# Retiming of the layer-norm statistics and normalisation slots in the pipelined attention stage

A Trainium2 kernel in raw Bass, reviewed for correctness before it was run.

## The reference

~~~python
import numpy as np
import jax
import jax.numpy as jnp
def _softmax(x, axis=-1):
    return jax.nn.softmax(x, axis=axis)
def _gelu(x):
    return jax.nn.gelu(x, approximate=True)
def _silu(x):
    return jax.nn.silu(x)
def _sigmoid(x):
    return jax.nn.sigmoid(x)
def _layernorm(x, axis=-1, eps=1e-05):
    m = jnp.mean(x, axis=axis, keepdims=True)
    v = jnp.var(x, axis=axis, keepdims=True)
    return (x - m) / jnp.sqrt(v + eps)
def _scatter_add(tgt, idx, src, axis=0):
    return tgt.at[idx].add(src)
def _segment_sum(src, seg, n):
    return jax.ops.segment_sum(src, seg, n)
kernel_name = 'mk_decoder_postln_d1_seqx_r4_689a29'
def setup_inputs(seed: int=0):
    np.random.seed(seed)
    _w = jnp.asarray
    def _rec_inputs():
        import jax
        import jax.numpy as jnp
        _rk = jax.random.key(seed)
        x = -0.0002928 + 1 * jax.random.normal(jax.random.fold_in(_rk, 1), (8, 256, 512), jnp.float32)
        _lenS = 256 - jax.random.randint(jax.random.fold_in(_rk, 7), (8,), 0, max(1, 256 // 4) + 1, jnp.int32)
        _lenS2 = 256 - jax.random.randint(jax.random.fold_in(_rk, 8), (8,), 0, max(1, 256 // 4) + 1, jnp.int32)
        fside_S2_0 = -0.00337071 + 1.01897 * jax.random.normal(jax.random.fold_in(_rk, 11), (256,), jnp.float32)
        _ctx_2048P = jax.random.normal(jax.random.fold_in(_rk, 12), (8, 16, 512), jnp.float32)
        _ctx_2048c = jax.random.dirichlet(jax.random.fold_in(_rk, 512), 0.3 * jnp.ones((16,), jnp.float32), (8, 256))
        _ctx_2048t = jnp.einsum('bsk,bkd->bsd', _ctx_2048c, _ctx_2048P)
        _ctx_2048t = _ctx_2048t * jax.lax.rsqrt(jnp.mean(jnp.square(_ctx_2048t)) + 1e-12) * 0.953939
        ctx_2048 = 0.000675642 + 1.00031 * (_ctx_2048t + 0.3 * jax.random.normal(jax.random.fold_in(_rk, 612), (8, 256, 512), jnp.float32))
        return (x, fside_S2_0, ctx_2048)
    x, fside_S2_0, ctx_2048 = _rec_inputs()
    def _L0_attn_setup():
        import jax, jax.numpy as jnp
        import numpy as np
        D_MODEL = 512
        NUM_HEADS = 16
        HEAD_DIM = D_MODEL // NUM_HEADS
        LAYER_IDX = 0
        NUM_LAYERS = 13
        REINIT_LAMBDA = 0.8
        def _heads(t, B, S):
            return t.reshape(B, S, NUM_HEADS, HEAD_DIM).transpose(0, 2, 1, 3)
        key = jax.random.key(seed)
        ks = jax.random.split(key, 8)
        B, S = (2, 512)
        x = jax.random.normal(ks[0], (B, S, D_MODEL), dtype=jnp.float32)
        init = 1.0 / np.sqrt(D_MODEL)
        def w(k):
            return jax.random.uniform(k, (D_MODEL, D_MODEL), dtype=jnp.float32, minval=-init, maxval=init)
        lam_init = REINIT_LAMBDA * ((LAYER_IDX + 1) / NUM_LAYERS)
        return {'x': x, 'q1_w': w(ks[1]), 'k1_w': w(ks[2]), 'q2_w': w(ks[3]), 'k2_w': w(ks[4]), 'v_w': w(ks[5]), 'o_w': w(ks[6]), 'lambda_param': jnp.full((NUM_HEADS,), lam_init, dtype=jnp.float32)}
    _L0_attn_all = _L0_attn_setup()
    _L0_attn_in = {k: v for k, v in _L0_attn_all.items() if k in ('q1_w', 'k1_w', 'q2_w', 'k2_w', 'v_w', 'o_w', 'lambda_param')}
    del _L0_attn_all
    def _L0_xattn_setup():
        import jax, jax.numpy as jnp
        import numpy as np
        key = jax.random.key(seed)
        ks = jax.random.split(key, 5)
        B, D, L, NH = (2, 256, 512, 8)
        H = D // NH
        return {'v': jax.random.normal(ks[0], (B, D, L), jnp.float32), 'k': jax.random.normal(ks[1], (H, L), jnp.float32) * 0.1, 'bias': jax.random.normal(ks[2], (D,), jnp.float32), 'x1': jax.random.normal(ks[3], (B, D, L), jnp.float32), 'x2': jax.random.normal(ks[4], (B, D, L), jnp.float32), 'num_heads': NH}
    _L0_xattn_all = _L0_xattn_setup()
    _L0_xattn_in = {k: v for k, v in _L0_xattn_all.items() if k in ('k',)}
    del _L0_xattn_all
    def _L0_ffn_setup():
        import jax, jax.numpy as jnp
        import numpy as np
        D_MODEL = 512
        HIDDEN = int(2 * D_MODEL * 4 / 3)
        def ternary_quant(w):
            s = jnp.mean(jnp.abs(w))
            q = jnp.clip(jnp.round(w / s), -1.0, 1.0) * s
            return w + jax.lax.stop_gradient(q - w)
        key = jax.random.key(seed)
        k0, k1, k2, k3 = jax.random.split(key, 4)
        x = jax.random.normal(k0, (4, 1024, D_MODEL), dtype=jnp.float32)
        std_in = 1.0 / np.sqrt(D_MODEL)
        std_h = 1.0 / np.sqrt(HIDDEN)
        w1 = jax.random.uniform(k1, (HIDDEN, D_MODEL), jnp.float32, -std_in, std_in)
        w3 = jax.random.uniform(k2, (HIDDEN, D_MODEL), jnp.float32, -std_in, std_in)
        w2 = jax.random.uniform(k3, (D_MODEL, HIDDEN), jnp.float32, -std_h, std_h)
        return {'x': x, 'w1': w1, 'w3': w3, 'w2': w2}
    _L0_ffn_all = _L0_ffn_setup()
    _L0_ffn_in = {k: v for k, v in _L0_ffn_all.items() if k in ('w1', 'w3', 'w2')}
    del _L0_ffn_all
    return {'x': x, 'fside_S2_0': fside_S2_0, 'ctx_2048': ctx_2048, 'L0_attn_q1_w': _L0_attn_in['q1_w'], 'L0_attn_k1_w': _L0_attn_in['k1_w'], 'L0_attn_q2_w': _L0_attn_in['q2_w'], 'L0_attn_k2_w': _L0_attn_in['k2_w'], 'L0_attn_v_w': _L0_attn_in['v_w'], 'L0_attn_o_w': _L0_attn_in['o_w'], 'L0_attn_lambda_param': _L0_attn_in['lambda_param'], 'L0_xattn_k': _L0_xattn_in['k'], 'L0_ffn_w1': _L0_ffn_in['w1'], 'L0_ffn_w3': _L0_ffn_in['w3'], 'L0_ffn_w2': _L0_ffn_in['w2']}
def reference(x, fside_S2_0, ctx_2048, L0_attn_q1_w, L0_attn_k1_w, L0_attn_q2_w, L0_attn_k2_w, L0_attn_v_w, L0_attn_o_w, L0_attn_lambda_param, L0_xattn_k, L0_ffn_w1, L0_ffn_w3, L0_ffn_w2):
    import jax
    import jax.numpy as jnp
    def _L0_attn_ref(x, q1_w, k1_w, q2_w, k2_w, v_w, o_w, lambda_param):
        import jax, jax.numpy as jnp
        import numpy as np
        D_MODEL = 512
        NUM_HEADS = 16
        HEAD_DIM = D_MODEL // NUM_HEADS
        LAYER_IDX = 0
        NUM_LAYERS = 13
        REINIT_LAMBDA = 0.8
        def _heads(t, B, S):
            return t.reshape(B, S, NUM_HEADS, HEAD_DIM).transpose(0, 2, 1, 3)
        B, S, _ = x.shape
        q1 = _heads(x @ q1_w.T, B, S)
        k1 = _heads(x @ k1_w.T, B, S)
        q2 = _heads(x @ q2_w.T, B, S)
        k2 = _heads(x @ k2_w.T, B, S)
        v = _heads(x @ v_w.T, B, S)
        scale = jnp.sqrt(jnp.float32(HEAD_DIM))
        attn1 = jax.nn.softmax(jnp.einsum('bhqd,bhkd->bhqk', q1, k1) / scale, axis=-1)
        attn2 = jax.nn.softmax(jnp.einsum('bhqd,bhkd->bhqk', q2, k2) / scale, axis=-1)
        lam = lambda_param.reshape(1, NUM_HEADS, 1, 1)
        out = jnp.einsum('bhqk,bhkd->bhqd', attn1 - lam * attn2, v)
        out = out.transpose(0, 2, 1, 3).reshape(B, S, D_MODEL)
        return out @ o_w.T
    def _L0_xattn_ref(v, k, bias, x1, x2, num_heads):
        import jax, jax.numpy as jnp
        import numpy as np
        B, D, L = v.shape
        H = D // num_heads
        fft_size = 2 * L
        vr = v.reshape(B, H, num_heads, L)
        x1r = x1.reshape(B, H, num_heads, L)
        x2r = x2.reshape(B, H, num_heads, L)
        kv = vr[:, :, :, None, :] * x2r[:, :, None, :, :]
        k_f = jnp.fft.rfft(k.astype(jnp.float32), n=fft_size)
        y = jnp.fft.irfft(jnp.fft.rfft(kv, n=fft_size) * k_f[None, :, None, None, :], n=fft_size)[..., :L]
        skip = bias.astype(jnp.float32).reshape(H, num_heads)[None, :, :, None, None]
        y = y + kv * skip
        out = jnp.einsum('bhijl,bhil->bhjl', y, x1r)
        return out.reshape(B, D, L)
    def _L0_ffn_ref(x, w1, w3, w2):
        import jax, jax.numpy as jnp
        import numpy as np
        D_MODEL = 512
        HIDDEN = int(2 * D_MODEL * 4 / 3)
        def ternary_quant(w):
            s = jnp.mean(jnp.abs(w))
            q = jnp.clip(jnp.round(w / s), -1.0, 1.0) * s
            return w + jax.lax.stop_gradient(q - w)
        w1q = ternary_quant(w1)
        w3q = ternary_quant(w3)
        w2q = ternary_quant(w2)
        h1 = jnp.einsum('bsd,hd->bsh', x, w1q)
        h3 = jnp.einsum('bsd,hd->bsh', x, w3q)
        g = jax.nn.silu(h1) * h3
        return jnp.einsum('bsh,dh->bsd', g, w2q)
    x = _layernorm(x + _L0_attn_ref(x, L0_attn_q1_w, L0_attn_k1_w, L0_attn_q2_w, L0_attn_k2_w, L0_attn_v_w, L0_attn_o_w, L0_attn_lambda_param), axis=-1)
    x = _layernorm(x + _L0_xattn_ref(x, L0_xattn_k, fside_S2_0, ctx_2048, ctx_2048, 8), axis=-1)
    x = _layernorm(x + _L0_ffn_ref(x, L0_ffn_w1, L0_ffn_w3, L0_ffn_w2), axis=-1)
    return x
_drawn_inputs = setup_inputs
def setup_inputs(seed=0):
    import zlib
    import numpy as np
    out = dict(_drawn_inputs(seed))
    spreads = {'L0_attn_lambda_param': (0.0615384615957737, 0.6)}
    factors = {'L0_attn_q1_w': 5.916, 'L0_attn_k1_w': 5.494, 'L0_attn_q2_w': 8.0, 'L0_attn_k2_w': 8.0}
    for name, (base, spread) in spreads.items():
        noise = np.random.default_rng([zlib.crc32(name.encode()), seed]).standard_normal(out[name].shape)
        drawn = base * np.exp(spread * noise) if base else spread * noise
        out[name] = jnp.asarray(drawn.astype(out[name].dtype))
    for name, factor in factors.items():
        out[name] = (out[name] * factor).astype(out[name].dtype)
    return out
~~~

## The kernel before

This version passed the check below.

Parts that the change does not touch are left out, as marked.

~~~python
from contextlib import ExitStack
import numpy as np
import concourse.bass as bass
from concourse import mybir
F32 = mybir.dt.float32
F16 = mybir.dt.float16
I32 = mybir.dt.int32
ALU = mybir.AluOpType
ACT = mybir.ActivationFunctionType
AX = mybir.AxisListType.X
RMAX = bass.bass_isa.ReduceOp.max
RADD = bass.bass_isa.ReduceOp.add
ds = bass.ds
P = 128
B, S, D = 8, 256, 512
H, HD = 16, 32
KC = D // P
SB = S // P
PER_BLK = P // HD
NBLK = H // PER_BLK
FILTERS, CH = 32, 8
CUT = 2
NEAR = (KC - CUT) * P
HID = 1365
HC = -(-HID // P)
WCOLS = KC * HC * P
EPS = 1e-5
EXP_MASK = 0x7F800000
RSQRT_SEED = 1597463007.0
Y2_SCALE = 1024.0
G_SCALE = 2.0 ** -24
CX, CQ1, CK1, CQ2, CK2, CV, CO, CK, CLAM = range(9)
NMAX = 9
def wait(eng, sem, value):
    if not (isinstance(value, int) and value <= 0):
        eng.wait_ge(sem, value)
def wait_alone(eng, sem, value, passed):
    if not (isinstance(value, int) and value <= 0):
        eng.wait_ge(sem, value)
        if not isinstance(value, int):
            eng.sem_inc(passed, 1)
class Chain:
    def __init__(self, eng, sem, base=0, passed=None):
        self.eng, self.sem, self.base, self.passed, self.n = eng, sem, base, passed, 0
    def then(self, ins):
        self.n += 1
        ins.then_inc(self.sem, 1)
        wait_alone(self.eng, self.sem, self.base + self.n, self.passed)
RSQRT_STEPS = 1 + 1 + 3 * 4
def rsqrt(chain, eng, out, var, tmp, which=slice(None)):
    safe, square = (x[:, which] for x in tmp)
    chain.then(eng.tensor_scalar(safe, var, EPS, None, ALU.add))
    chain.then(eng.tensor_scalar(out.bitcast(I32), safe.bitcast(I32), -0.5, RSQRT_SEED, ALU.mult, ALU.add))
    for _ in range(3):
        chain.then(eng.tensor_tensor(square, out, out, ALU.mult))
        chain.then(eng.tensor_tensor(square, square, safe, ALU.mult))
        chain.then(eng.tensor_scalar(square, square, -0.5, 1.5, ALU.mult, ALU.add))
        chain.then(eng.tensor_tensor(out, out, square, ALU.mult))
EARLY = 4
X_PIECES = 4
X_PART = KC * S // 2
def x_part(k):
    return slice(k * X_PART, (k + 1) * X_PART)
def weight_hi(act, t, staged, i):
    act.activation(t["w"](0, i), staged, ACT.Copy, scale=t["scale"][:, CQ1 + i:CQ1 + i + 1]).then_inc(t["w_hi_ready"], 1)
def weight_lo(dve, t, staged, i):
    dve.wait_ge(t["w_hi_ready"], i + 1)
    dve.scalar_tensor_tensor(out=t["w"](1, i), in0=staged, scalar=t["scale"][:, CQ1 + i:CQ1 + i + 1],
                             in1=t["w"](0, i), op0=ALU.mult, op1=ALU.subtract).then_inc(t["w_lo_ready"], 1)
def prepare(nc, t, d):
    with ExitStack() as ctx:
        sb = lambda name, shape, dt: ctx.enter_context(nc.sbuf_tensor(name, shape, dt))
        sem = lambda name: ctx.enter_context(nc.semaphore(name))
        w_stage = sb("w_stage", [P, EARLY, KC * D], F32)
        staged = lambda i: w_stage[:, i, :] if i < EARLY else t["late_stage"](i)
        x_stage = sb("x_stage", [P, B * KC * S], F32)
        filt = sb("filt", [FILTERS, D + P], F32)
        filt_halves = sb("filt_halves", [FILTERS, 2, D + P], F16)
        filt_whole = sb("filt_whole", [FILTERS, NEAR + P], F32)
        lam = sb("lam", [P, H], F32)
        part_max = sb("part_max", [P, NMAX], F32)
        x_max = sb("x_max", [P, X_PIECES], F32)
        maxima = sb("maxima", [P, NMAX], F32)
        pow2 = sb("pow2", [P, NMAX], F32)
        tmp = sb("prep_tmp", [P, 4], F32)
        w_loaded = [sem(f"w_loaded{i}") for i in range(6)]
        x_loaded = [sem(f"x_all_loaded{k}") for k in range(X_PIECES)]
        x_piece = lambda k: slice(k * (B * KC * S // X_PIECES), (k + 1) * (B * KC * S // X_PIECES))
        filt_loaded, lam_loaded = sem("filt_loaded"), sem("lam_loaded")
        max_ready, all_max, scaled = sem("max_ready"), sem("all_max"), sem("scales_ready")
        prep_chain = sem("prep_chain")
        w_hi_ready = t["w_hi_ready"]
        filt_hi_ready, filt_lo_ready, filt_stored = sem("filt_hi_ready"), sem("filt_lo_ready"), sem("filt_stored")
        filt_whole_ready = sem("filt_whole_ready")
        ident_zero, ident_ready = sem("ident_zero"), sem("ident_ready")
        block = ctx.enter_context(nc.Block())
        @block.sync
        def _(sp):
            sp.dma_start(filt[:], d["filt"]).then_inc(filt_loaded, 16)
            sp.dma_start(lam[:], d["lam"].rearrange("(o h) -> o h", o=1).broadcast_to([P, H])).then_inc(lam_loaded, 16)
            for k in range(X_PIECES):
                sp.dma_start(x_stage[:, x_piece(k)], d["xT"][:, x_piece(k)]).then_inc(x_loaded[k], 16)
            for i in range(6):
                sp.dma_start(staged(i), d["wproj"][:, i, :]).then_inc(w_loaded[i], 16)
            sp.wait_ge(filt_hi_ready, 1)
            sp.wait_ge(filt_lo_ready, 1)
            sp.dma_start(d["filt_halves"].rearrange("a f n -> f a n"), filt_halves[:]).then_inc(filt_stored, 16)
            sp.wait_ge(filt_whole_ready, 1)
            sp.dma_start(d["filt_whole"], filt_whole[:]).then_inc(filt_stored, 16)
            sp.wait_ge(filt_stored, 32)
        @block.gpsimd
        def _(pool):
            pool.memset(t["ident"][:], 0.0).then_inc(ident_zero, 1)
            pool.wait_ge(ident_zero, 1)
            pool.affine_select(out=t["ident"][:], in_=t["ident"][:], compare_op=ALU.not_equal, fill=1.0, base=0,
                               pattern=[[-1, P]], channel_multiplier=1).then_inc(ident_ready, 1)
            pool.wait_ge(max_ready, 1)
            pool.partition_all_reduce(maxima[:], part_max[:], P, RMAX).then_inc(all_max, 1)
            pool.wait_ge(ident_ready, 1)
        @block.scalar
        def _(act):
            act.wait_ge(scaled, 1)
            for k in range(2):
                act.activation(t["x_hi"][:, 0, x_part(k)], x_stage[:, x_part(k)], ACT.Copy, scale=t["scale"][:, CX:CX + 1]).then_inc(t["x_hi_ready"], 1)
            act.activation(filt_halves[:, 0, :], filt[:], ACT.Copy, scale=t["scale"][0:FILTERS, CK:CK + 1]).then_inc(filt_hi_ready, 1)
            act.activation(filt_whole[:], filt[:, 0:NEAR + P], ACT.Copy, scale=t["scale"][0:FILTERS, CK:CK + 1]).then_inc(filt_whole_ready, 1)
            for i in range(EARLY):
                weight_hi(act, t, staged(i), i)
        @block.vector
        def _(dve):
            ch = Chain(dve, prep_chain)
            ch.then(dve.memset(part_max[:], 0.0))
            dve.wait_ge(filt_loaded, 16)
            ch.then(dve.tensor_reduce(part_max[0:FILTERS, CK:CK + 1], filt[:], AX, ALU.max, apply_absolute_value=True))
            dve.wait_ge(lam_loaded, 16)
            ch.then(dve.tensor_reduce(part_max[:, CLAM:CLAM + 1], lam[:], AX, ALU.max, apply_absolute_value=True))
            ch.then(dve.tensor_scalar(part_max[:, CLAM:CLAM + 1], part_max[:, CLAM:CLAM + 1], 1.0, None, ALU.add))
            for k in range(X_PIECES):
                dve.wait_ge(x_loaded[k], 16)
                ch.then(dve.tensor_reduce(x_max[:, k:k + 1], x_stage[:, x_piece(k)], AX, ALU.max, apply_absolute_value=True))
            ch.then(dve.tensor_reduce(part_max[:, CX:CX + 1], x_max[:], AX, ALU.max))
            for i in range(6):
                dve.wait_ge(w_loaded[i], 16)
                ch.then(dve.tensor_reduce(part_max[:, CQ1 + i:CQ1 + i + 1], staged(i), AX, ALU.max, apply_absolute_value=True))
            dve.nop().then_inc(max_ready, 1)
            dve.wait_ge(all_max, 1)
            ch.then(dve.tensor_scalar(maxima[:], maxima[:], 1e-30, None, ALU.max))
            ch.then(dve.tensor_scalar(pow2[:].bitcast(I32), maxima[:].bitcast(I32), EXP_MASK, None, ALU.bitwise_and))
            ch.then(dve.reciprocal(t["scale"][:], pow2[:]))
            ch.then(dve.tensor_scalar(t["scale"][:, CX:CO + 1], t["scale"][:, CX:CO + 1], 4.0, None, ALU.mult))
            ch.then(dve.tensor_scalar(t["scale"][:, CK:CK + 1], t["scale"][:, CK:CK + 1], 8192.0, None, ALU.mult))
            ch.then(dve.tensor_scalar(t["scale"][:, CLAM:CLAM + 1], t["scale"][:, CLAM:CLAM + 1], 0.5, None, ALU.mult))
            dve.nop().then_inc(scaled, 1)
            ch.then(dve.reciprocal(t["unscale"][:], t["scale"][:]))
            un = t["unscale"]
            ch.then(dve.tensor_tensor(tmp[:, 0:1], un[:, CX:CX + 1], un[:, CX:CX + 1], ALU.mult))
            ch.then(dve.tensor_tensor(tmp[:, 2:3], un[:, CQ1:CQ1 + 1], un[:, CK1:CK1 + 1], ALU.mult))
            ch.then(dve.tensor_tensor(tmp[:, 3:4], un[:, CQ2:CQ2 + 1], un[:, CK2:CK2 + 1], ALU.mult))
            ch.then(dve.tensor_scalar(t["score_scale"][:], tmp[:, 2:4], tmp[:, 0:1], float(HD) ** -0.5, ALU.mult, ALU.mult))
            ch.then(dve.tensor_tensor(tmp[:, 1:2], un[:, CX:CX + 1], un[:, CLAM:CLAM + 1], ALU.mult))
            ch.then(dve.tensor_tensor(tmp[:, 2:3], un[:, CV:CV + 1], un[:, CO:CO + 1], ALU.mult))
            ch.then(dve.tensor_tensor(t["attn_unscale"][:], tmp[:, 1:2], tmp[:, 2:3], ALU.mult))
            ch.then(dve.memset(t["mix_factor"][:, :, 0], 1.0))
            ch.then(dve.tensor_scalar(t["mix_factor"][:, :, 0], t["mix_factor"][:, :, 0], t["scale"][:, CLAM:CLAM + 1], None, ALU.mult))
            ch.then(dve.tensor_scalar(t["mix_factor"][:, :, 1], lam[:], t["scale"][:, CLAM:CLAM + 1], -1.0, ALU.mult, ALU.mult))
            ch.then(dve.tensor_scalar(t["neg_score_scale"][:], t["score_scale"][:], -1.0, None, ALU.mult))
            for k in range(2):
                dve.wait_ge(t["x_hi_ready"], k + 1)
                dve.scalar_tensor_tensor(out=t["x_lo"][:, 0, x_part(k)], in0=x_stage[:, x_part(k)], scalar=t["scale"][:, CX:CX + 1],
                                         in1=t["x_hi"][:, 0, x_part(k)], op0=ALU.mult, op1=ALU.subtract).then_inc(t["x_lo_ready"], 1)
            dve.wait_ge(filt_hi_ready, 1)
            dve.scalar_tensor_tensor(out=filt_halves[:, 1, :], in0=filt[:], scalar=t["scale"][0:FILTERS, CK:CK + 1],
                                     in1=filt_halves[:, 0, :], op0=ALU.mult, op1=ALU.subtract).then_inc(filt_lo_ready, 1)
            for i in range(EARLY):
                weight_lo(dve, t, staged(i), i)
COEF_LAG, MIX_LAG, TR_LAG, PV_LAG, O_LO_LAG = 1, 2, 3, 4, 5
O_SLOTS, RESID_SLOTS, STATS_SLOTS, Y1_SLOTS, YT_SLOTS = (5, 7), (6, 8), (7, 9), (11, 12), (13, 15)
V_SLOTS = (9, 11)
SUM_SLOTS = (10, 12, 14)
X_HI_SLOTS, X_LO_SLOTS = (11, 13), (13, 15)
LATE_HI_SLOTS, LATE_LO_SLOTS = (2, 6), (3, 7)
CTX_SLOTS = (3, 5, 7, 10)
CHUNK = WCOLS // B
TOEP_FILTERS = 8
TOEP_PARTS = 3 * FILTERS // TOEP_FILTERS
PAIRS = 2 * NBLK
COPIES = PER_BLK * 3
def attention(nc, t, d):
    with ExitStack() as ctx:
        sb = lambda name, shape, dt: ctx.enter_context(nc.sbuf_tensor(name, shape, dt))
        sem = lambda name: ctx.enter_context(nc.semaphore(name))
        w_hi, w_lo, ident = 0, 1, t["ident"]
        w4 = lambda half, i: t["w"](half, i).rearrange("p (c n) -> p c n", c=KC)
        xT = sb("xT", [P, 2, KC * S], F32)
        x_hi, x_lo = t["x_hi"], t["x_lo"]
        qk = sb("qk", [P, 2, 4, 2, S], F16)
        stack = sb("stack", [3 * HD, 2, NBLK, PER_BLK, 2, S], F16)
        v = sb("v", [P, 2, SB, D], F32)
        row_max = sb("row_max", [P, 2, 2, SB], F32)
        neg_bias = sb("neg_bias", [P, 2, 2, SB], F32)
        probs = t["probs"]
        sums = sb("sums", [P, 4, 2, SB], F32)
        inv = sb("inv", [P, 4, 2, SB], F32)
        coef = sb("coef", [P, 4, 2, SB], F32)
        scaled2 = sb("scaled2", [P, 2, SB, S], F32)
        mixed = sb("mixed", [P, 2, SB, S], F32)
        mixedT = sb("mixedT", [P, 2, SB, S], F32)
        o_hi = sb("o_hi", [P, NBLK, S], F16)
        o_lo = sb("o_lo", [P, NBLK, S], F16)
        x_rows = sb("x_rows", [P, SB, D], F32)
        resid = sb("resid", [P, SB, D], F32)
        stats = sb("stats", [P, SB, 6], F32)
        moments = sb("moments", [P, SB, 2], F32)
        rstd = sb("rstd", [P, SB], F32)
        nt = [sb(f"newton{k}", [P, SB], F32) for k in range(2)]
        y1 = sb("y1", [P, 2, SB, D], F32)
        w_chunk = sb("w_chunk", [P, 3, CHUNK], F32)
        ps_s = ctx.enter_context(nc.psum_tensor("ps_s", [P, 4, SB, S], F32))
        ps_t = ctx.enter_context(nc.psum_tensor("ps_t", [P, SB, S], F32))
        ps_o = ctx.enter_context(nc.psum_tensor("ps_o", [P, 512], F32))
        ps_p = ctx.enter_context(nc.psum_tensor("ps_p", [P, 2, S], F32))
        ps_g = ctx.enter_context(nc.psum_tensor("ps_g", [P, 512], F32))
        xT_loaded, rows_loaded, chunk_loaded, y1_stored = sem("xT_loaded"), sem("rows_loaded"), sem("chunk_loaded"), sem("y1_stored")
        chunk_summed = sem("chunk_summed")
        x_hi_ready, x_lo_ready = t["x_hi_ready"], t["x_lo_ready"]
        qk_done, qk_hi, qk_lo, stacked = sem("qk_done"), sem("qk_hi"), sem("qk_lo"), sem("stacked")
        v_done, v_ready = sem("v_done"), sem("v_ready")
        scores_done, max_done, bias_ready, exp_done = sem("scores_done"), sem("max_done"), sem("bias_ready"), sem("exp_done")
        inv_done, coef_ready, scaled2_ready, mix_done = sem("inv_done"), sem("coef_ready"), sem("scaled2_ready"), sem("mix_done")
        tr_done, mixedT_ready, pv_done, o_hi_ready, o_lo_ready = (
            sem("tr_done"), sem("mixedT_ready"), sem("pv_done"), sem("o_hi_ready"), sem("o_lo_ready"))
        proj_done, resid_done, stats_done, moments_done = sem("proj_done"), sem("resid_done"), sem("stats_done"), sem("moments_done")
        rstd_chain, y1_ready, yT_done, yT_ready = sem("rstd_chain"), sem("y1_ready"), sem("yT_done"), sem("yT_ready")
        ctx_loaded = [sem(f"ctx_loaded{c}") for c in range(KC)]
        cmax_chain, cmax_ready, call_max_ready, ctx_scale_ready = sem("cmax_chain"), sem("cmax_ready"), sem("call_max_ready"), sem("ctx_scale_ready")
        ctx_chunk = lambda c: t["ctx_T"][:, c * B:c * B + B, :]
        passed = sem("passed_attention")
        block = ctx.enter_context(nc.Block())
        def pair_sum(slot, now):
            return ps_p if now["attend"] else ps_s[:, slot // 2 % 4]
        PREPARE, FIRST, FULL, LAST, DRAIN = (
            dict(project=p, attend=a, close=c) for p, a, c in
            ((True, False, False), (True, True, False), (True, True, True), (False, True, True), (False, False, True)))
        def steps(eng, step):
            step(-1, 1, PREPARE, None)
            step(0, 0, FIRST, PREPARE)
            with eng.Fori(1, B - 2, 2) as b:
                step(b, 1, FULL, FIRST)
                step(b + 1, 0, FULL, FULL)
            step(B - 1, 1, LAST, FULL)
            step(B, 0, DRAIN, LAST)
        def lagging(b, par, slot, lag, now):
            if slot >= lag:
                return (b, slot - lag, par) if now["attend"] else None
            return (b - 1, slot - lag + H, 1 - par) if now["close"] else None
        @block.sync
        def _(sp):
            def step(b, par, now, before):
                n, m = b + 1, b - 1
                if now["project"]:
                    wait_alone(sp, x_hi_ready, n * 2, passed)
                    wait_alone(sp, x_lo_ready, n * 2, passed)
                    wait_alone(sp, xT_loaded, 16 * n, passed)
                    sp.dma_start(xT[:, par, :], d["xT"][:, ds((n + 1) * (KC * S), KC * S)]).then_inc(xT_loaded, 16)
                    wait_alone(sp, chunk_summed, n * 3, passed)
                    sp.dma_start(w_chunk[:], d["wffn"][:, :, ds(n * CHUNK, CHUNK)]).then_inc(chunk_loaded, 16)
                if now == LAST:
                    sp.wait_ge(qk_done, B * PAIRS)
                    sp.wait_ge(v_done, B * SB)
                    for c in range(KC):
                        sp.dma_start(ctx_chunk(c), d["ctxT"][:, c * B:c * B + B, :]).then_inc(ctx_loaded[c], 16)
                for blk in range(NBLK):
                    if now["attend"] and blk == 2:
                        wait_alone(sp, resid_done, b * SB, passed)
                        sp.dma_start(x_rows[:].rearrange("p (o s) n -> p o s n", o=1),
                                     d["x"][ds(b, 1)].rearrange("o (s p) n -> p o s n", p=P)).then_inc(rows_loaded, 16)
                    if now["close"] and blk == 3:
                        wait_alone(sp, y1_ready, (m + 1) * SB, passed)
                        sp.dma_start(d["y1_rows"][ds(m, 1)].rearrange("o (s p) n -> p o s n", p=P),
                                     y1[:, 1 - par, :, :].rearrange("p (o s) n -> p o s n", o=1)).then_inc(y1_stored, 16)
                        wait_alone(sp, y1_stored, 16 * (m + 1), passed)
                    if now["project"]:
                        wait_alone(sp, qk_lo, n * PAIRS + 2 * blk + 2, passed)
                        if now["attend"]:
                            wait_alone(sp, scores_done, b * H + 4 * blk + 4, passed)
                        wait_alone(sp, stacked, (n * NBLK + blk) * COPIES * 16, passed)
                        for j in range(PER_BLK):
                            for row, halves in enumerate((slice(0, 3, 2), slice(0, 4, 3), slice(1, 3))):
                                sp.dma_start(stack[HD * row:HD * row + HD, :, blk, j, :, :],
                                             qk[HD * j:HD * j + HD, blk % 2, halves, :, :]).then_inc(stacked, 16)
            steps(sp, step)
        @block.tensor
        def _(pe):
            def freed(b, now, kind, k):
                n, m = b + 1, b - 1
                if k == 1:
                    s, value = {"o": (resid_done, m * SB + 1), "v": (v_ready, n * SB + 1), "yT": (yT_ready, m * 2 + 1)}[kind]
                elif kind == "o":
                    s, value = yT_ready, m * 2
                elif kind == "v" and now["close"]:
                    s, value = resid_done, (m + 1) * SB
                elif now["project"]:
                    s, value = v_ready, (n + (kind == "yT")) * SB
                else:
                    s, value = resid_done, (m + 1) * SB
                wait(pe, s, value)
            def step(b, par, now, before):
                n, m = b + 1, b - 1
                if now["project"]:
                    pe.wait_ge(x_lo_ready, (n + 1) * 2)
                for slot in range(H):
                    if now["attend"]:
                        blk, j = slot // PER_BLK, slot % PER_BLK
                        if j == 0:
                            pe.wait_ge(stacked, (b * NBLK + blk + 1) * COPIES * 16)
                        wait(pe, exp_done, b * H + slot - 1)
                        for w in range(2):
                            for s in range(SB):
                                ins = pe.matmul(ps_s[:, 2 * (slot % 2) + w, s, :], stack[:, 0, blk, j, w, s * P:s * P + P],
                                                stack[:, 1, blk, j, w, :], start=True, stop=True)
                        ins.then_inc(scores_done, 1)
                    if now["project"] and slot % 2 == 0:
                        blk, w_at = slot // 4, slot % 4
                        wait(pe, qk_lo, n * PAIRS + slot // 2 if now["attend"] else slot // 2 - 3)
                        for i in range(2):
                            for c in range(KC):
                                for k, (w, x) in enumerate(((w_hi, x_hi), (w_hi, x_lo), (w_lo, x_hi))):
                                    ins = pe.matmul(pair_sum(slot, now)[:, i, :], w4(w, w_at + i)[:, c, blk * P:blk * P + P],
                                                    x[:, 1 - par, c * S:c * S + S], start=(c == 0 and k == 0), stop=(c == KC - 1 and k == 2))
                        ins.then_inc(qk_done, 1)
                    if now["project"] and slot in V_SLOTS:
                        s = V_SLOTS.index(slot)
                        if before is None:
                            pe.wait_ge(t["w_lo_ready"], 5)
                        freed(b, now, "v", s)
                        for c in range(KC):
                            for k, (x, w) in enumerate(((x_hi, w_hi), (x_lo, w_hi), (x_hi, w_lo))):
                                ins = pe.matmul(ps_g[:], x[:, 1 - par, c * S + s * P:c * S + s * P + P], w4(w, 4)[:, c, :],
                                                start=(c == 0 and k == 0), stop=(c == KC - 1 and k == 2))
                        ins.then_inc(v_done, 1)
                    if now["close"] and slot in O_SLOTS:
                        s = O_SLOTS.index(slot)
                        pe.wait_ge(o_lo_ready, (m + 1) * NBLK)
                        freed(b, now, "o", s)
                        for c in range(KC):
                            for k, (o, w) in enumerate(((o_hi, w_hi), (o_lo, w_hi), (o_hi, w_lo))):
                                ins = pe.matmul(ps_g[:], o[:, c, s * P:s * P + P], w4(w, 5)[:, c, :],
                                                start=(c == 0 and k == 0), stop=(c == KC - 1 and k == 2))
                        ins.then_inc(proj_done, 1)
                    if now["close"] and slot in YT_SLOTS:
                        k = YT_SLOTS.index(slot)
                        pe.wait_ge(y1_ready, (m + 1) * SB)
                        freed(b, now, "yT", k)
                        for c in range(2):
                            for s in range(SB):
                                ins = pe.matmul(ps_g[:, c * S + s * P:c * S + s * P + P],
                                                y1[:, 1 - par, s, (2 * k + c) * P:(2 * k + c + 1) * P], ident[:],
                                                start=True, stop=True, is_transpose=True, skip_group_check=True)
                        ins.then_inc(yT_done, 1)
                    if (at := lagging(b, par, slot, TR_LAG, now)) is not None:
                        q, h, _ = at
                        pe.wait_ge(mix_done, q * H + h + 1)
                        wait(pe, mixedT_ready, q * H + h)
                        for kb in range(SB):
                            for s in range(SB):
                                ins = pe.matmul(ps_t[:, kb, s * P:s * P + P], mixed[:, h % 2, s, kb * P:kb * P + P], ident[:],
                                                start=True, stop=True, is_transpose=True, skip_group_check=True)
                        ins.then_inc(tr_done, 1)
                    if (at := lagging(b, par, slot, PV_LAG, now)) is not None:
                        q, h, qp = at
                        blk, j = h // PER_BLK, h % PER_BLK
                        if h == 0:
                            pe.wait_ge(v_ready, (q + 1) * SB)
                        if j == 0:
                            wait(pe, o_lo_ready, q * NBLK + blk)
                        pe.wait_ge(mixedT_ready, q * H + h + 1)
                        for kb in range(SB):
# ... lines 378 to 386 left out
        def _(act):
# ... lines 388 to 406 left out
            def step(b, par, now, before):
                n, m = b + 1, b - 1
                for slot in range(H):
# ... lines 410 to 437 left out
                    if now["project"] and slot in V_SLOTS:
# ... lines 439 to 441 left out
                        act.copy(v[:, 1 - par, s, :], ps_g[:]).then_inc(v_ready, 1)
                    if now["close"] and slot in YT_SLOTS:
                        k = YT_SLOTS.index(slot)
                        act.wait_ge(yT_done, m * 2 + k + 1)
                        act.copy(t["y1T"][:, 2 * k:2 * k + 2, ds(m, 1), :],
# ... lines 447 to 458 left out
        def _(pool):
            def step(b, par, now, before):
                m = b - 1
                for slot in range(H):
                    if (at := lagging(b, par, slot, COEF_LAG, now)) is not None:
# ... lines 464 to 466 left out
                        pool.tensor_tensor(scaled2[:, h % 2], probs[:, h % 4, 1], coef[:, h % 4, 1].unsqueeze(2).broadcast_to([P, SB, S]),
                                           ALU.mult).then_inc(scaled2_ready, 1)
                    if now["close"] and slot == STATS_SLOTS[-1]:
                        wait_alone(pool, moments_done, (m + 1) * SB, passed)
                        rsqrt(Chain(pool, rstd_chain, m * RSQRT_STEPS, passed), pool, rstd[:], moments[:, :, 1], nt)
# ... lines 472 to 475 left out
        def _(dve):
# ... lines 477 to 485 left out
            def step(b, par, now, before):
                n, m = b + 1, b - 1
                for slot in range(H):
# ... lines 489 to 522 left out
                    if (at := lagging(b, par, slot, O_LO_LAG, now)) is not None and at[1] % PER_BLK == PER_BLK - 1:
# ... lines 524 to 526 left out
                        dve.tensor_tensor(o_lo[:, blk, :], ps_o[:, 0:S], o_hi[:, blk, :], ALU.subtract).then_inc(o_lo_ready, 1)
                    if now["close"] and slot in STATS_SLOTS:
                        s = STATS_SLOTS.index(slot)
                        dve.wait_ge(resid_done, m * SB + s + 1)
                        dve.bn_stats(stats[:, s, :], resid[:, s, :]).then_inc(stats_done, 1)
                    if now["close"] and slot in RESID_SLOTS:
                        s = RESID_SLOTS.index(slot)
                        dve.wait_ge(proj_done, m * SB + s + 1)
                        if s == 0:
# ... lines 536 to 540 left out
                    if now["project"] and slot in SUM_SLOTS:
                        k = SUM_SLOTS.index(slot)
                        dve.wait_ge(chunk_loaded, (n + 1) * 16)
                        dve.tensor_reduce(t["w_sums"][:, ds(n, 1), k:k + 1], w_chunk[:, k:k + 1, :].unsqueeze(1), AX, ALU.add,
                                          apply_absolute_value=True).then_inc(chunk_summed, 1)
                    if now["close"] and slot in STATS_SLOTS:
                        s = STATS_SLOTS.index(slot)
                        wait_alone(dve, stats_done, m * SB + s + 1, passed)
                        dve.bn_aggr(moments[:, s, :], stats[:, s, :]).then_inc(moments_done, 1)
                    if now["close"] and slot in Y1_SLOTS:
                        s = Y1_SLOTS.index(slot)
                        dve.wait_ge(rstd_chain, (m + 1) * RSQRT_STEPS)
                        if isinstance(b, int):
# ... lines 554 to 580 left out
FW = WCOLS // FILTERS
GROUPS = KC * B
def convolution(nc, t, d):
    with ExitStack() as ctx:
        sb = lambda name, shape, dt: ctx.enter_context(nc.sbuf_tensor(name, shape, dt))
        sem = lambda name: ctx.enter_context(nc.semaphore(name))
# ... lines 587 to 606 left out
        ps = ctx.enter_context(nc.psum_tensor("ps_conv", [P, 2, KC, 512], F32))
# ... lines 608 to 788 left out
OUT_LAG = 2
BACK_AT, RESID_AT, STATS_AT, RSTD_AT, Y2_AT, Y2T_AT, Y2_HI_AT, Y2_LO_AT = 1, (2, 3), (3, 4), 4, 7, HC - 1, HC - 1, HC
RESID3_AT, STATS3_AT, OUT_AT = 0, (1, 2), 8
def feed_forward(nc, t, d):
    with ExitStack() as ctx:
        sb = lambda name, shape, dt: ctx.enter_context(nc.sbuf_tensor(name, shape, dt))
        sem = lambda name: ctx.enter_context(nc.semaphore(name))
# ... lines 796 to 816 left out
        ps_f = ctx.enter_context(nc.psum_tensor("ps_f", [P, 2, 512], F32))
        ps_h = ctx.enter_context(nc.psum_tensor("ps_h", [P, 4, 2, S], F32))
        ps_y = ctx.enter_context(nc.psum_tensor("ps_y", [P, SB, D], F32))
# ... lines 820 to 1052 left out
def build(nc, d):
    t = {}
    with ExitStack() as ctx:
        def keep(scope, name, shape, dt=F32):
            t[name] = scope.enter_context(nc.sbuf_tensor(name, shape, dt))
# ... lines 1058 to 1073 left out
        for name in ("x_hi_ready", "x_lo_ready", "w_hi_ready", "w_lo_ready"):
            t[name] = ctx.enter_context(nc.semaphore(name))
        t["ctx_scaled"] = ctx.enter_context(nc.semaphore("ctx_scaled"))
        t["toep_written"] = ctx.enter_context(nc.semaphore("toep_written"))
# ... lines 1078 to 1090 left out
def kernel(x, fside_S2_0, ctx_2048, L0_attn_q1_w, L0_attn_k1_w, L0_attn_q2_w, L0_attn_k2_w, L0_attn_v_w, L0_attn_o_w,
# ... lines 1092 to 1110 left out
    d = {k: nc.dram_tensor(f"in_{k}", a.shape, mybir.dt.from_np(a.dtype), kind="ExternalInput").ap() for k, a in arrays.items()}
    d["out"] = nc.dram_tensor("out_y", (B, S, D), F32, kind="ExternalOutput").ap()
    d["y1_rows"] = nc.dram_tensor("y1_rows", (B, S, D), F32, kind="Internal").ap()
    d["filt_halves"] = nc.dram_tensor("filt_halves_dram", (2, FILTERS, D + P), F16, kind="Internal").ap()
    d["filt_whole"] = nc.dram_tensor("filt_whole_dram", (FILTERS, NEAR + P), F32, kind="Internal").ap()
    d["toeplitz_near"] = nc.dram_tensor("toeplitz_near", (FILTERS, P, NEAR), F32, kind="Internal").ap()
    d["toeplitz"] = nc.dram_tensor("toeplitz", (FILTERS, 2, P, D), F16, kind="Internal").ap()
# ... lines 1118 to 1121 left out
~~~

## The change

The attention stage runs a 16-slot software pipeline per batch, and the closing work of the previous batch (projection, residual, statistics, normalisation, transpose) is spread over fixed slots. The change moves the statistics from slots 7 and 9 to 8 and 10, two slots behind their residuals, so that the Vector engine waits less for results it has just issued. The normalisation moves to slot 12, after the Newton rsqrt that GpSimd now starts in slot 10. The transposes keep slots 13 and 15.

~~~diff
--- before.py
+++ after.py
@@ -173,9 +173,9 @@
                                      in1=filt_halves[:, 0, :], op0=ALU.mult, op1=ALU.subtract).then_inc(filt_lo_ready, 1)
             for i in range(EARLY):
                 weight_lo(dve, t, staged(i), i)
 COEF_LAG, MIX_LAG, TR_LAG, PV_LAG, O_LO_LAG = 1, 2, 3, 4, 5
-O_SLOTS, RESID_SLOTS, STATS_SLOTS, Y1_SLOTS, YT_SLOTS = (5, 7), (6, 8), (7, 9), (11, 12), (13, 15)
+O_SLOTS, RESID_SLOTS, STATS_SLOTS, Y1_SLOTS, YT_SLOTS = (5, 7), (6, 8), (8, 10), (12, 12), (13, 15)
 V_SLOTS = (9, 11)
 SUM_SLOTS = (10, 12, 14)
 X_HI_SLOTS, X_LO_SLOTS = (11, 13), (13, 15)
 LATE_HI_SLOTS, LATE_LO_SLOTS = (2, 6), (3, 7)
~~~

## The check

The check is the build for the chip, then a run in the instruction-level simulator with its race detector on. The run must end, and the outputs must be finite and agree with the reference within bounds. The ways it can end:

A. it passes
B. a data race: two accesses to the same memory (SBUF, PSUM or DRAM) that nothing orders, a PSUM bank conflict among them
C. a semaphore race: a wait that different increments can meet, or an increment or clear that is not ordered with a wait and can change what the wait sees
D. deadlock or hang: instructions wait on each other for ever, whether the build finds the cycle, the simulator stops, or the run times out
E. NaN or inf turns up in an output or on the way
F. wrong values: finite, but they differ from the reference by more than the check allows
G. a read of memory that was never written or still holds another tile's data, or an access out of bounds
H. the build refuses the kernel: no space, an operand or instruction that the hardware rules do not allow, or a check of the builder such as low-precision accumulation
I. the chip stops the program with an error

## The review, before the run

The change edits only slot tables, so the questions are how each table is consumed, what each slot increments, and whether any cross-engine order is reversed.

**STATS_SLOTS (8, 10), Vector side.** `resid` s=0 is written in slot 6 and s=1 in slot 8. `bn_stats` for s=0 now comes first in slot 8 and waits `resid_done >= m*SB + 1`, which slot 6 supplies. In slot 10, s=1 waits for `m*SB + 2`, which slot 8 supplies. `bn_aggr` follows in the same slot behind `wait_alone(dve, stats_done, m * SB + s + 1, passed)`. There are two increments per batch, as before. Safe.

**STATS_SLOTS[-1] = 10, GpSimd side.** `rsqrt` waits `moments_done >= (m + 1) * SB`, met by Vector slot 10. GpSimd's own slot-10 `scaled2` (h=9) is issued before it, and Vector mixes h=9 only in slot 11. Vector slot 12 needs h=10, which GpSimd issues in slot 11 after the rsqrt, and the rsqrt needs nothing later than Vector slot 10. No cycle. The chain is 1+1+12 = 14 steps, equal to `RSQRT_STEPS`, so the base `m * RSQRT_STEPS` still fits.

**PSUM bank `ps_g`.** `freed` uses `resid_done`, `v_ready` and `yT_ready`. RESID, V, O and YT slots do not move, so the order of users of that bank is unchanged.

**Y1_SLOTS (12, 12).** This is the place that deserves the least trust. The consumer is:

`if now["close"] and slot in Y1_SLOTS:`
`s = Y1_SLOTS.index(slot)`

The test runs once per value of `slot` in `range(H)`. The old table (11, 12) matched twice, giving s=0 and s=1. With (12, 12) the test is true once, and `index(12)` returns the first position, so s=0. The body is never emitted with s=1. The second half of `y1` for each batch is not written, and its `y1_ready` increment does not exist.

The body's tail is left out. The previous version passed with two visits per batch and waits of `(m + 1) * SB`, so each visit supplies one increment.

**Counts on `y1_ready`.** The first closing step is the first trip of `Fori`, b=1 and m=0:
- Vector supplies 1.
- PE in slot 13 executes `pe.wait_ge(y1_ready, (m + 1) * SB)`, which needs 2.
- SP at `blk == 3` executes `wait_alone(sp, y1_ready, (m + 1) * SB, passed)`, which also needs 2.

**Whether a later increment can release them.** The next increment is the s=0 visit of m=1, in step b=2, slot 12 on Vector. Before it, Vector must pass `dve.wait_ge(proj_done, m * SB + s + 1)` in slot 6 of that step, which needs 3. PE has produced only the two `proj_done` increments of m=0 (slots 5 and 7) and is parked in slot 13 of step b=1. Its remaining scores, transposes and PV matmuls for that batch are parked behind the same wait. Vector therefore cannot reach b=2 slot 12, PE cannot leave b=1 slot 13, and the cycle is closed. ACT waits on `yT_done` and joins the stall.

**Could something else be reported first?** The unwritten half of `y1` is read only behind the waits that never pass, so no NaN, stale read or wrong output is reached. The `y1` store to DRAM sits behind the same count. Reuse of `resid`, `moments` and `rstd` by m=1 needs progress that does not happen. Up to the stall, the moved statistics keep their semaphores, so a race report is unlikely. Shapes, dtypes and memory sizes do not change, so the build has no reason to refuse the kernel.

Chances: A 2%, B 1%, C 1%, D 92%, E 1%, F 1%, G 1%, H 0.5%, I 0.5%.

Forecast: D

## The result

The version deadlocked.

~~~text
DeadlockException: Deadlock detected!
simulate(): machine quiescent with 6 timeline(s) still parked — deadlock:
  core 0 I-1852: parked on SemWait { wait: SyncWait { sync_type: semaphore, id: 157, ant_name: Some("y1_ready"), wait_mode: sem_ge_reg, wait_value: None, wait_reg: Some("PE_tmp_1695") }, receive_overhead_ns: 12 }
  core 0 I-3320: parked on SemWait { wait: SyncWait { sync_type: semaphore, id: 147, ant_name: Some("tr_done"), wait_mode: sem_ge_reg, wait_value: None, wait_reg: Some("Activation_tmp_3250") }, receive_overhead_ns: 8 }
  core 0 I-4055: parked on SemWait { wait: SyncWait { sync_type: semaphore, id: 144, ant_name: Some("coef_ready"), wait_mode: sem_ge_reg, wait_value: None, wait_reg: Some("Pool_tmp_4052") }, receive_overhead_ns: 8 }
  core 0 I-461: parked on SemWait { wait: SyncWait { sync_type: semaphore, id: 157, ant_name: Some("y1_ready"), wait_mode: sem_ge_reg, wait_value: None, wait_reg: Some("SP_tmp_423") }, receive_overhead_ns: 0 }
  core 0 I-4969: parked on SemWait { wait: SyncWait { sync_type: semaphore, id: 139, ant_name: Some("scores_done"), wait_mode: sem_ge_reg, wait_value: None, wait_reg: Some("DVE_tmp_4966") }, receive_overhead_ns: 11 }
  core 0 I-9929: parked on DeviceAcquire { device: Engine { engine: Activation, component: WAIT_STAGE }, role: OTHER, parts: DeviceParts { mask: 65535, mode: 0 } }
  Core 0: DVE waits for PE, PE waits for DVE.
  The program has branches, so an instruction said to be still to come may never run.
  Core 0: DVE is stuck at I-4969 (EventSemaphore, just before kernel.py:496): scores_done (Sem139) is 30 and must be >= 31. PE I-1347 (Matmult, kernel.py:319) adds 1 on each pass of its loop, and PE is stuck in that loop at I-1852; 47 more instructions would add to it.
  Core 0: PE is stuck at I-1852 (EventSemaphore, just before kernel.py:356): y1_ready (Sem157) is 1 and must be >= 2. DVE I-4937 (TensorScalarPtr, kernel.py:556) adds 1 on each pass of its loop, and DVE is stuck in that loop at I-4969; 3 more instructions would add to it.
  Core 0: SP is stuck at I-461 (EventSemaphore, just before kernel.py:279): y1_ready (Sem157) is 1 and must be >= 2. DVE I-4937 (TensorScalarPtr, kernel.py:556) adds 1 on each pass of its loop, and DVE is stuck in that loop at I-4969; 3 more instructions would add to it.
  Core 0: PL is stuck at I-4055 (EventSemaphore, just before kernel.py:467): coef_ready (Sem144) is 29 and must be >= 30. DVE I-4654 (TensorTensor, kernel.py:509) adds 1 on each pass of its loop, and DVE is stuck in that loop at I-4969; 48 more instructions would add to it.
[cut]
~~~

## The repair

A later version passed the same check. Against the failing version:

~~~diff
--- before.py
+++ after.py
@@ -168,22 +168,22 @@
                 dve.wait_ge(t["x_hi_ready"], k + 1)
                 dve.scalar_tensor_tensor(out=t["x_lo"][:, 0, x_part(k)], in0=x_stage[:, x_part(k)], scalar=t["scale"][:, CX:CX + 1],
                                          in1=t["x_hi"][:, 0, x_part(k)], op0=ALU.mult, op1=ALU.subtract).then_inc(t["x_lo_ready"], 1)
             dve.wait_ge(filt_hi_ready, 1)
             dve.scalar_tensor_tensor(out=filt_halves[:, 1, :], in0=filt[:], scalar=t["scale"][0:FILTERS, CK:CK + 1],
                                      in1=filt_halves[:, 0, :], op0=ALU.mult, op1=ALU.subtract).then_inc(filt_lo_ready, 1)
             for i in range(EARLY):
                 weight_lo(dve, t, staged(i), i)
 COEF_LAG, MIX_LAG, TR_LAG, PV_LAG, O_LO_LAG = 1, 2, 3, 4, 5
-O_SLOTS, RESID_SLOTS, STATS_SLOTS, Y1_SLOTS, YT_SLOTS = (5, 7), (6, 8), (8, 10), (12, 12), (13, 15)
+O_SLOTS, RESID_SLOTS, STATS_SLOTS, Y1_SLOTS, YT_SLOTS = (5, 7), (6, 8), (7, 9), (11, 12), (13, 15)
 V_SLOTS = (9, 11)
 SUM_SLOTS = (10, 12, 14)
-X_HI_SLOTS, X_LO_SLOTS = (11, 13), (13, 15)
+X_HI_SLOTS, X_LO_SLOTS = (7, 9), (10, 12)
 LATE_HI_SLOTS, LATE_LO_SLOTS = (2, 6), (3, 7)
 CTX_SLOTS = (3, 5, 7, 10)
 CHUNK = WCOLS // B
 TOEP_FILTERS = 8
 TOEP_PARTS = 3 * FILTERS // TOEP_FILTERS
 PAIRS = 2 * NBLK
 COPIES = PER_BLK * 3
 def attention(nc, t, d):
     with ExitStack() as ctx:
~~~

## Why

**The fault.** The line is `O_SLOTS, RESID_SLOTS, STATS_SLOTS, Y1_SLOTS, YT_SLOTS = (5, 7), (6, 8), (8, 10), (12, 12), (13, 15)`. The Vector code consumes the fourth table with `if now["close"] and slot in Y1_SLOTS:` and `s = Y1_SLOTS.index(slot)`, inside `for slot in range(H)`. The test is true once, at slot 12, and `index(12)` gives 0. The normalisation for s=1 is never built, and neither is its increment of `y1_ready`.

The tool's count fits this. There are four closing steps in the program text: two FULL steps in the loop, then LAST and DRAIN. One increment in each gives four instructions. The tool names I-4937 and "3 more instructions would add to it". Two visits per step would have given eight.

**Code order.** The step is b=1, m=0, the first closing step. PE needs `(m + 1) * SB` = 2.

- **PE, slot 13:** it issues the scores of slot 13, then reaches `pe.wait_ge(y1_ready, (m + 1) * SB)`. The scores of slot 14 come later in its stream.
- **Vector:** slot 12 gives its only `y1_ready` increment of the step. In slot 14 it waits for the scores of that slot. Its next `y1_ready` increment is in slot 12 of the following step, later in its stream.

**Who waits for whom.** `scores_done` is 30, which is 16 for b=0 plus 14 for slots 0 to 13 of b=1. Vector needs 31, the scores of slot 14, which PE holds behind its wait. PE needs `y1_ready` at 2 and it is 1; the next increment is held by Vector behind the scores wait. This is the reported cycle: "DVE waits for PE, PE waits for DVE."

SP stands at the same missing count, in `wait_alone(sp, y1_ready, (m + 1) * SB, passed)`. GpSimd waits for `coef_ready` at 30, which Vector supplies; 29 = 16 + 13 fits head 13, reached in slot 14. An Activation instruction is parked on `tr_done`. PE issues its transposes of `mixed` for slot 13 after the stuck wait. These three are consequences.

**The repair.** Restoring `Y1_SLOTS` to (11, 12) cures the fault. Two distinct slots match, `index` gives 0 and then 1, and both halves are written and counted in Vector's slots 11 and 12, so PE's wait in slot 13 can be met. No wait was loosened, so nothing is silenced.

Restoring `STATS_SLOTS` to (7, 9) is not what removes this deadlock. In the failing run Vector passed `dve.wait_ge(rstd_chain, (m + 1) * RSQRT_STEPS)` for m=0 with statistics at (8, 10), since `y1_ready` reached 1. `X_HI_SLOTS` and `X_LO_SLOTS` changed to (7, 9) and (10, 12), and neither feeds `y1_ready`, so they have nothing to do with the fault.

**Not settled.** No run shows (8, 10) together with distinct normalisation slots over all batches; that is not run. The listing is cut; it shows I-9929 parked for Activation's wait stage and does not say which line of the code that is.

## On a chip

The fault would hang a chip too: the increment is absent from the instruction stream, so PE and SP would wait for a count that cannot arrive. This rests on the code and on the Trainium skill's page "Debugging Trainium Hangs", which lists an unsatisfiable set of semaphore waits as a cause of kernel hangs that end in an execution timeout; no chip run is shown.

## The review in hindsight

The review was right. The deciding step was to evaluate the table through its consumer: "With (12, 12) the test is true once, and `index(12)` returns the first position, so s=0." Comparing one increment with `(m + 1) * SB` = 2 then gave the same waiters, count and step as the tool.

Two details of the stall differ from the tool's report. The review closed the cycle with Vector's `proj_done` wait in slot 6 of step b=2. That argument holds, since Vector must pass that wait too, but Vector in fact stopped earlier, in slot 14 of step b=1, on `scores_done` at 30 against 31. The review's remark that PE's "remaining scores" were parked behind the same wait already held that link, but it was not followed to the next slot.

It also placed ACT at `yT_done`, while the tool shows an Activation wait parked on `tr_done`. The line at which Vector stopped and much of ACT are left out above, so neither place could be read directly. Neither difference affects the outcome.

## What to carry to other kernels

When a schedule table is read with `slot in TABLE` and `TABLE.index(slot)`, every entry must be distinct: a duplicate silently drops one unit of work together with its semaphore increment. After any retiming, evaluate the consumer for each slot and compare the increments per trip with the counts that other engines wait for. Then follow each parked engine in its own code order to the next thing it owes the others, to judge whether a later increment could still release the wait; a wait released that way would be met without the dropped work.
